# A change to a kernel

A Trainium2 kernel in raw Bass. Each change is traced through the code before it is run; then its result is given, and at the end why.

## The inputs

From the reference program:

~~~python
kernel_name = 'mk_xattn_seq_d2_seqx_r4_a7b5fe'
~~~

The reference program's inputs, by name, type and shape:

~~~text
x: float32 [16, 128, 512]
ctx_2048: float32 [16, 128, 512]
mask_1x1xSxS2_fc1: float32 [1, 1, 128, 128]
mask_Bx1xSxS2_ff1: float32 [16, 1, 128, 128]
mask_BxS2_bf1: bool [16, 128]
L0_xattn_ln1_s: float32 [512]
L0_xattn_ln1_b: float32 [512]
L0_xattn_w_qkv: float32 [512, 1536]
L0_xattn_b_qkv: float32 [1536]
L0_xattn_w_ao: float32 [512, 512]
L0_xattn_b_ao: float32 [512]
L0_xattn_ln2_s: float32 [512]
L0_xattn_ln2_b: float32 [512]
L0_xattn_w_q: float32 [512, 512]
L0_xattn_b_q: float32 [512]
L0_xattn_w_kv: float32 [512, 1024]
L0_xattn_b_kv: float32 [1024]
L0_xattn_w_co: float32 [512, 512]
L0_xattn_b_co: float32 [512]
L0_xattn_ln3_s: float32 [512]
L0_xattn_ln3_b: float32 [512]
L0_xattn_w1: float32 [512, 2048]
L0_xattn_b1: float32 [2048]
L0_xattn_w2: float32 [2048, 512]
L0_xattn_b2: float32 [512]
L1_xattn_Wq: float32 [512, 512]
L1_xattn_Wk: float32 [512, 512]
L1_xattn_Wv: float32 [512, 512]
L1_xattn_Wo: float32 [512, 512]
L1_xattn_ln_gamma: float32 [512]
L1_xattn_ln_beta: float32 [512]
L1_xattn_gate: float32 [1]
~~~

## The kernel

This version passes the check below. Parts that the changes do not touch are left out, as marked.

~~~python
from contextlib import ExitStack
import concourse.bass as bass
from concourse import mybir
NB, T, H = 16, 128, 512
NH, HD = 16, 32
KC = H // 128
GB = 2
GT = GB * T
NG = NB // GB
FF = 4 * H
NPAIR = FF // 256
SLOTS = 8
STG = 4
FIRST, SECOND = "first half", "second half"
EPS = 1e-5
SCALE = float(HD) ** -0.5
GELU_A, GELU_C = 0.044715, 0.7978845608028654
UNITS = {"A": dict(q=0, k=1, v=2, o=3), "B": dict(q=4, k=5, v=6, o=7), "D": dict(k=16, v=17, q=18, o=19)}
W1_UNIT = [8, 10, 12, 14]
W2_UNIT = [9, 11, 13, 15]
COL = dict(ln1_s=0, ln1_b=4, ln2_s=8, ln2_b=12, ln3_s=16, ln3_b=20, lna_s=24, lna_b=28,
           A_q=32, A_k=36, B_q=40, B_k=44, b1=48)
NCOL = 48 + FF // 128
ROW = dict(A_v=0, A_o=1, B_v=2, B_o=3, C_o=4)
ROW_SLOT = dict(A_v=0, A_o=1, B_v=0, B_o=2, C_o=1)
class Mark:
    def __init__(self, counter, value):
        self.counter, self.value = counter, value
class Counter:
    def __init__(self, sem, strides):
        self.sem, self.n, self.strides = sem, 0, strides
class Marks:
    def __init__(self, nc, ctx):
        self.nc, self.ctx = nc, ctx
        self.counters, self.made = [], []
        self.loop = None
        self.waited = {}
    def counter(self, name, attention=0, hidden=0):
        c = Counter(self.ctx.enter_context(self.nc.semaphore(name)), dict(attention=attention, hidden=hidden))
        c.name = name
        self.counters.append(c)
        return c
    def now(self, *counters):
        return [Mark(c, c.n) for c in counters]
    def up(self, instruction, counter, by=1):
        instruction.then_inc(counter.sem, by)
        counter.n += by
        mark = Mark(counter, counter.n)
        if self.loop:
            self.made.append(mark)
        return mark
    def wait(self, engine, *marks):
        for mark in marks:
            if mark is None:
                continue
            c = mark.counter
            key = (engine.engine, c.name)
            if self.waited.get(key, 0) >= mark.value:
                continue
            self.waited[key] = mark.value
            value = mark.value
            if self.loop and c.strides[self.loop[1]]:
                self.moving.add(c.name)
                assert mark.value > 0, c.name
                value = self.loop[0] * c.strides[self.loop[1]] + value
            engine.wait_ge(c.sem, value)
    def run(self, kind, turns, body):
        before = {c.name: c.n for c in self.counters}
        with self.nc.Fori(0, turns) as i:
            self.loop, self.waited, self.made, self.moving = (i, kind), {}, [], set()
            body(i)
        for c in self.counters:
# ... lines 73 to 75 left out
            for mark in self.made:
                if mark.counter is c:
                    mark.value += grown * (turns - 1)
        self.loop, self.waited, self.made = None, {}, []
def build(nc, x, enc, mask_a, mask_b, mask_d, weights, columns, rows, gate, ident_in, out):
    f32, f32r, u8 = mybir.dt.float32, mybir.dt.float32r, mybir.dt.uint8
    ALU, ACT, AX = mybir.AluOpType, mybir.ActivationFunctionType, mybir.AxisListType
    pe, dve, act, pool, sp = nc.tensor, nc.vector, nc.scalar, nc.gpsimd, nc.sync
    ctx = ExitStack()
    with ctx:
        def sb(name, shape, dt=f32):
            return ctx.enter_context(nc.sbuf_tensor(name, shape, dt))
        whi = sb("weights_hi", [128, SLOTS, KC, H], f32r)
        wlo = sb("weights_lo", [128, SLOTS, KC, H], f32r)
        raw = sb("weights_raw", [128, STG, H])
# ... lines 91 to 97 left out
        prob = sb("prob", [128, 2, NH * T])
# ... lines 99 to 101 left out
        msk = sb("mask", [128, 2, T])
        mbias = sb("mask_bias", [128, 2, T])
        mrow = sb("mask_rows", [128, 2, T], u8)
        cols = sb("columns", [128, NCOL])
        brow = sb("bias_rows", [128, 3, H])
        ident = sb("identity", [128, 128])
# ... lines 108 to 111 left out
        negmax = sb("negmax", [128, 2, NH])
        total = sb("total", [128, 2, NH])
        rtotal = sb("rtotal", [128, 2, NH])
        gatec = sb("gate", [128, 2])
        ps = ctx.enter_context(nc.psum_tensor("psum", [128, 8, 512], f32))
        S_BANK = 0
        T_BANK = 4
        U_BANK = 6
        xs = [x] + [nc.dram_tensor(f"stream{n}", (NB * T, H), f32, kind="Internal").ap() for n in (1, 2, 3)] + [out]
        m = Marks(nc, ctx)
        up, wait = m.up, m.wait
        c_first = m.counter("identity_and_columns_loaded")
# ... lines 124 to 127 left out
        c_raw = [m.counter(f"raw{k}_loaded", attention=16) for k in range(STG)]
        c_whi = m.counter("w_hi", attention=4)
        c_wlo = m.counter("w_lo", attention=4)
        c_wld = m.counter("w_lo_by_dve")
        c_lnx = [m.counter(f"ln_tile{t}_loaded", attention=32, hidden=32) for t in range(2)]
# ... lines 133 to 142 left out
        c_rlo = m.counter("raw_fill_lo", attention=4)
        c_res = [m.counter(f"residual{t}_loaded", attention=32, hidden=32) for t in range(2)]
        c_store = [m.counter(f"residual{t}_stored", attention=32, hidden=32) for t in range(2)]
        c_resb = m.counter("residual_plus_bias", attention=4, hidden=4)
        c_mload = [m.counter(f"mask{t}_loaded", attention=32) for t in range(2)]
        c_mb = m.counter("mask_bias_made", attention=4)
        c_mb2 = m.counter("mask_bias_inf", attention=4)
        c_scores = m.counter("scores", attention=4)
        c_masked = m.counter("masked", attention=8)
        c_biased = m.counter("biased", attention=8)
        c_max = m.counter("row_max", attention=8)
        c_exp = m.counter("exps", attention=16)
        c_rt = m.counter("row_sum_inverse", attention=4)
        c_prob = m.counter("probabilities", attention=8)
        c_tr = m.counter("prob_transposed", attention=16)
        c_pta = m.counter("probT_by_act", attention=8)
        c_ptd = m.counter("probT_by_dve", attention=8)
        c_pv = m.counter("prob_times_v", attention=16)
        c_chi = m.counter("ctx_hi", attention=4)
# ... lines 162 to 168 left out
        c_h = m.counter("hidden", hidden=16)
# ... lines 170 to 180 left out
        bank_free = [[] for _ in range(8)]
        at = {}
        def get(key):
            return at.get(key)
        def load_bias_row(name):
            return up(sp.dma_start(brow[:, ROW_SLOT[name], :], rows[ROW[name]:ROW[name] + 1, :].to_broadcast([128, H])), c_const, 16)
        pool.memset(power[:, :], -0.5).then_inc(c_power.sem, 1)
        pool.wait_ge(c_power.sem, 1)
        def fixed(engine):
            if m.loop:
                engine.nop(nofuse=True)
        def load_tile(t, src, row, counter):
            wait(sp, get(("lnx free", t)))
            at["lnx", t] = up(sp.dma_start(lnx[:, t, :], src[bass.ds(row, T), :]), counter[t], 16)
        def load_weight(unit, chunk, buf):
            wait(sp, get(("raw free", buf)))
            at["raw", buf] = up(sp.dma_start(raw[:, buf, :], weights[unit, chunk, :, :]) if isinstance(unit, int)
                                else sp.dma_start(raw[:, buf, :], weights[bass.ds(unit, 1), chunk, :, :].rearrange("a p n -> (a p) n")),
                                c_raw[buf], 16)
        def split_weight(slot, chunk, buf, by=pool, counter=None):
            if isinstance(slot, int):
                dst_hi, dst_lo = whi[:, slot, chunk, :], wlo[:, slot, chunk, :]
            else:
                dst_hi, dst_lo = (w[:, bass.ds(slot, 1), chunk, :].rearrange("p a n -> p (a n)") for w in (whi, wlo))
            free = None if m.loop else get(("slot free", slot))
            wait(act, at["raw", buf], free)
            hi = up(act.activation(dst_hi, raw[:, buf, :], ACT.Copy), c_whi)
            wait(by, hi, at["raw", buf])
            at["w"] = at["w", slot if isinstance(slot, int) else "loop"] = at["raw free", buf] = up(
                by.tensor_tensor(dst_lo, raw[:, buf, :], dst_hi.bitcast(f32), ALU.subtract), counter or c_wlo)
        def statistics():
            for t in range(GB):
                wait(dve, at["lnx", t], get("xhat"))
                a = up(dve.bn_stats(stats[:, t, :], lnx[:, t, :]), c_stat)
            for t in range(GB):
                wait(dve, a)
                fixed(dve)
                b = up(dve.bn_aggr(mv[:, t, :], stats[:, t, :]), c_stat)
            wait(pool, b)
            fixed(pool)
            c = up(pool.tensor_scalar(rstd[:, :], mv[:, :, 1], EPS, None, ALU.add), c_rstd)
            wait(pool, c)
            at["rstd"] = up(pool.tensor_tensor(rstd[:, :], rstd[:, :], power[:, :], ALU.pow), c_rstd)
        def normalise():
            for t in range(GB):
                wait(dve, at["rstd"])
                at["xhat"] = at["tile", t] = up(dve.tensor_scalar(
                    lnx[:, t, :], lnx[:, t, :], mv[:, t, 0:1], rstd[:, t:t + 1], ALU.subtract, ALU.mult), c_xhat)
        def fill_transpose(t, ln):
            wait(pe, at["tile", t] if ln else at["lnx", t], *bank_free[T_BANK + t])
            for c in range(KC):
                last = pe.transpose(ps[:, T_BANK + t, 128 * c:128 * c + 128], lnx[:, t, 128 * c:128 * c + 128], ident[:, :])
            at["ft", t] = up(last, c_ft if ln else c_fr)
        def fill_split(t, ln, buf, ln_name):
            hi, lo = (v[:, buf, :, T * t:T * t + T] for v in (xhi, xlo))
            src = ps[:, T_BANK + t, :].rearrange("p (c n) -> p c n", c=KC)
            free = at.get(("inputs free", buf))
            if ln:
                y = lnx[:, t, :].rearrange("p (c n) -> p c n", c=KC)
                g0, b0 = COL[ln_name + "_s"], COL[ln_name + "_b"]
                wait(act, at["ft", t])
                for c in range(KC):
                    last = act.activation(y[:, c, :], src[:, c, :], ACT.Identity, bias=cols[:, b0 + c:b0 + c + 1],
                                          scale=cols[:, g0 + c:g0 + c + 1])
                done = up(last, c_y)
                bank_free[T_BANK + t] = [done]
                wait(dve, done, free)
                a = up(dve.tensor_copy(hi, y), c_fhi)
                wait(pool, a, free)
                b = up(pool.tensor_tensor(lo, y, hi.bitcast(f32), ALU.subtract), c_flo)
                at["lnx free", t] = b
            else:
                at["lnx free", t] = at["ft", t]
                wait(act, at["ft", t], free)
                a = up(act.activation(hi, src, ACT.Copy), c_rhi)
                wait(dve, a, free)
                b = up(dve.tensor_tensor(lo, src, hi.bitcast(f32), ALU.subtract), c_rlo)
                bank_free[T_BANK + t] = [b]
            at["inputs", buf, t] = b
            at["inputs hi", buf, t] = a
        def project(phase, name, half, g_par, buf, bank, parts=(0, 1)):
            slot = UNITS[phase][name] % SLOTS
            if 0 in parts:
                wait(pe, *[at["inputs", buf, t] for t in (range(GB) if name != "v" else [half])], *bank_free[bank])
            for part in parts:
                if name == "v":
                    tok = slice(T * half, T * half + T)
                    todo = [(c, ps[:, bank, :], a[:, buf, c, tok], w[:, slot, c, :], 3 * c + n)
                            for c in range(2 * part, 2 * part + 2) for n, (a, w) in enumerate(((xhi, whi), (xhi, wlo), (xlo, whi)))]
                else:
                    o = slice(128 * (2 * half + part), 128 * (2 * half + part) + 128)
                    todo = [(c, ps[:, bank, GT * part:GT * part + GT], w[:, slot, c, o], a[:, buf, c, :], 3 * c + n)
                            for c in range(KC) for n, (w, a) in enumerate(((whi, xhi), (whi, xlo), (wlo, xhi)))]
                for c, dst, stationary, moving, n in todo:
                    last = pe.matmul(dst, stationary, moving, start=n == 0, stop=n == 3 * KC - 1)
            if 1 not in parts:
                return
            done = up(last, c_u)
            at["inputs free", buf] = at["slot free", slot] = done
            if name == "v":
                old = get(("v free", g_par))
                if phase == "D":
                    wait(act, done, old)
                    e = up(act.activation(vv[:, g_par, half, :], ps[:, bank, :], ACT.Copy), c_uv)
                else:
                    wait(dve, done, old)
                    e = up(dve.tensor_tensor(vv[:, g_par, half, :], ps[:, bank, :], brow[:, ROW_SLOT[phase + "_v"], :], ALU.add), c_ud)
            else:
                dst = (qT if name == "q" else kT)[:, g_par, 2 * half:2 * half + 2, :]
                wait(act, done, get(("qk free", g_par)))
                if phase == "D":
                    e = up(act.activation(dst, ps[:, bank, :].rearrange("p (c n) -> p c n", c=2), ACT.Copy), c_ua)
                else:
                    col = COL[f"{phase}_{name}"] + 2 * half
                    for k in range(2):
                        last = act.activation(dst[:, k, :], ps[:, bank, GT * k:GT * k + GT], ACT.Identity,
                                              bias=cols[:, col + k:col + k + 1])
                    e = up(last, c_ua)
            at[name, g_par] = e
            bank_free[bank] = [e]
        def unit_list(phase):
            if phase == "A":
                return [("q", 0, None), ("q", 1, None), ("k", 0, None), ("k", 1, None), ("v", 0, None), ("v", 1, None)]
            return [("k", 0, 0), ("k", 1, 0), ("v", 0, 0), ("v", 1, 0), ("q", 0, 1), ("q", 1, 1)]
        def mask_bias(phase, b, par):
            if phase == "B":
                wait(dve, at["mask", par], get(("mask bias free", par)))
                at["mask bias", par] = up(dve.tensor_scalar(mbias[:, par, :], msk[:, par, :], 1.0, 10000.0, ALU.subtract, ALU.mult), c_mb)
            if phase == "D":
                row = mrow[:, par, :]
                wait(dve, at["mask", par], get(("mask bias free", par)))
                a = at["mask free", par] = up(dve.tensor_scalar(mbias[:, par, :], row, 1.0, 3e38, ALU.subtract, ALU.mult), c_mb)
                wait(dve, a)
                at["mask bias", par] = up(dve.tensor_scalar(mbias[:, par, :], mbias[:, par, :], 4.0, None, ALU.mult), c_mb2)
        def period(phase, b, k, prev, cur=True, units=None, fills=(), weight=None, pieces=(), hidden=(), tight=False):
            par, gp, half = k % 2, (k // 2) % 2, k % 2
            pp = 1 - par
            pgp, phalf = ((k - 1) // 2) % 2, (k - 1) % 2
            P, Pp = prob[:, par, :], prob[:, pp, :]
            heads = lambda v: v.rearrange("p (h n) -> p h n", n=T)
            if prev:
                pph, pb = prev
                v_ready = at["v", pgp]
                wait(sp, get(("stored", pp)))
                at["res", pp] = up(sp.dma_start(res[:, pp, :], xs["ABCD".index(pph)][bass.ds(pb * T, T), :]), c_res[pp], 16)
            for t in range(GB if fills else 0):
                src, row, ln_name, buf = fills
                load_tile(t, src, row + t * T, c_lnx if ln_name else c_rawx)
            if weight:
                load_weight(weight[0], weight[2], k % STG)
# ... lines 331 to 334 left out
            def split_piece(n):
                if n < len(pieces):
                    split_weight(pieces[n][0] % SLOTS, pieces[n][1], spare[n % 3])
                    if n + 3 < len(pieces):
                        load_weight(*pieces[n + 3], spare[n])
            def ride(place):
                if place in hidden:
                    hidden[place]()
            if cur:
                wait(pe, at["q", gp], at["k", gp], *(f for j in range(4) for f in bank_free[j]))
                for c in range(KC):
                    for j in range(4):
                        r, tk = slice(32 * j, 32 * j + 32), slice(T * half, T * half + T)
                        last = pe.matmul(ps[:, S_BANK + j, T * c:T * c + T], qT[r, gp, c, tk], kT[r, gp, c, tk], start=True, stop=True)
                scores = up(last, c_scores)
                if half == 1:
                    at["qk free", gp] = scores
                mask_bias(phase, b, par)
                Sps = ps[:, 0:4, :].rearrange("p a n -> p (a n)")
                for h in range(2):
                    s = slice(1024 * h, 1024 * h + 1024)
                    wait(dve, scores, at["mask bias", par if phase != "A" else 0], get(("prob free", par)), const)
                    other = (msk[:, par if phase == "B" else 0, :] if phase != "D" else mbias[:, par, :])
                    at["masked", h] = up(dve.scalar_tensor_tensor(
                        heads(P[:, s]), heads(Sps[:, s]), SCALE, other.unsqueeze(1).to_broadcast([128, 8, T]),
                        ALU.mult, ALU.add if phase == "D" else ALU.mult), c_masked)
                    bank_free[2 * h] = bank_free[2 * h + 1] = [at["masked", h]]
                if phase == "D":
                    at["mask bias free", par] = at["masked", 1]
                if phase != "D":
                    at["mask free", par if phase == "B" else 0] = at["masked", 1]
                if phase != "D":
                    for h in range(2):
                        s = slice(1024 * h, 1024 * h + 1024)
                        wait(pool, at["masked", h], at["mask bias", par if phase == "B" else 0])
                        mb = mbias[:, par if phase == "B" else 0, :]
                        at["masked", h] = up(pool.tensor_tensor(heads(P[:, s]), heads(P[:, s]),
                                                                mb.unsqueeze(1).to_broadcast([128, 8, T]), ALU.add), c_biased)
                    at["mask bias free", par if phase == "B" else 0] = at["masked", 1]
            if cur and phase != "A" and not (isinstance(b, int) and b == NB - 1):
                load_mask(phase, b, k)
            def row_max(h):
                wait(dve, at["masked", h], get(("max free", par)))
                at["max", h] = up(dve.tensor_reduce(negmax[:, par, 8 * h:8 * h + 8], heads(P[:, 1024 * h:1024 * h + 1024]),
                                                    AX.X, ALU.max, negate=True), c_max)
            def exps(q):
                wait(act, at["max", q // 2], at["masked", q // 2], get(("total free", par)))
                for s in range(4 * q, 4 * q + 4):
                    last = act.activation(P[:, T * s:T * s + T], P[:, T * s:T * s + T], ACT.Exp,
                                          bias=negmax[:, par, s:s + 1], accum_out=total[:, par, s:s + 1])
                at["exp"] = up(last, c_exp)
            def unit(n, bank, parts=(0, 1)):
                if units:
                    uph, lst, ugp = units
                    if n >= len(lst) or lst[n] is None:
                        return
                    name, hf, buf = lst[n]
                    project(uph, name, hf, ugp, ugp if buf is None else buf, bank, parts)
            def transpose_prob(c):
                bank = T_BANK + c % 2
                wait(pe, at["prob", pp], *bank_free[bank])
                for j in range(4):
                    last = pe.transpose(ps[:, bank, T * j:T * j + T], Pp[:, T * (4 * j + c):T * (4 * j + c) + T], ident[:, :])
                done = up(last, c_tr)
                if c == KC - 1:
                    at["prob free", pp] = done
                if c % 2 == 0:
                    wait(act, done, get(("probT free", 0)))
                    e = up(act.activation(probT[:, 0, :], ps[:, bank, :], ACT.Copy), c_pta)
                else:
                    wait(dve, done, get(("probT free", 1)))
                    e = up(dve.tensor_copy(probT[:, 1, :], ps[:, bank, :]), c_ptd)
                bank_free[bank] = [e]
                at["probT", c % 2] = e
            def times_v(c):
                wait(pe, at["probT", c % 2], *([v_ready] + bank_free[0] if c == 0 else []))
                for j in range(4):
                    o = (4 * c + j) * HD
                    last = pe.matmul(ps[32 * j:32 * j + 32, 0, T * c:T * c + T], vv[:, pgp, phalf, o:o + HD],
                                     probT[:, c % 2, T * j:T * j + T], start=True, stop=True)
                at["pv"] = at["probT free", c % 2] = up(last, c_pv)
                if c == KC - 1 and phalf == 1:
                    at["v free", pgp] = at["pv"]
            def context_split():
                wait(act, at["pv"], get("ctx free"))
                a = up(act.activation(chi[:, 0, :], ps[:, 0, :], ACT.Copy), c_chi)
                wait(dve, a, get("ctx free"))
                at["ctx"] = up(dve.tensor_tensor(clo[:, 0, :], ps[:, 0, :], chi[:, 0, :].bitcast(f32), ALU.subtract), c_clo)
                bank_free[0] = [at["ctx"]]
# ... lines 424 to 445 left out
            if prev and pph != "D":
                wait(pool, at["res", pp], const)
                resb = up(pool.tensor_tensor(res[:, pp, :], res[:, pp, :], brow[:, ROW_SLOT[pph + "_o"], :], ALU.add), c_resb)
            if normal:
# ... lines 450 to 467 left out
            if not cur:
                split_piece(0)
            if tight or not cur:
                split_piece(1)
            split_piece(2)
            for t in range(GB if fills else 0):
                fill_transpose(t, normal)
                fill_split(t, normal, fills[3], fills[2])
            if cur:
                exps(3)
            split_piece(3)
            if prev:
                ride("before output")
                slot = UNITS[pph]["o"] % SLOTS
                wait(pe, at["ctx"], *bank_free[U_BANK + 1])
                n = 0
                for c in range(KC):
                    cs = slice(T * c, T * c + T)
                    for a, w in ((chi, whi), (chi, wlo), (clo, whi)):
                        last = pe.matmul(ps[:, U_BANK + 1, :], a[:, 0, cs], w[:, slot, c, :], start=n == 0, stop=n == 3 * KC - 1)
# ... lines 488 to 492 left out
                else:
                    wait(dve, done, at["res", pp])
                    e = up(dve.scalar_tensor_tensor(res[:, pp, :], ps[:, U_BANK + 1, :], gatec[:, 1:2], res[:, pp, :],
                                                    ALU.mult, ALU.add), c_x)
                bank_free[U_BANK + 1] = [e]
                wait(sp, e)
                at["stored", pp] = up(sp.dma_start(xs["ABCD".index(pph) + 1][bass.ds(pb * T, T), :], res[:, pp, :]), c_store[pp], 16)
            if cur:
                wait(dve, at["exp"])
                r = up(dve.reciprocal(rtotal[:, par, :], total[:, par, :]), c_rt)
                at["total free", par] = r
                at["max free", par] = at["exp"]
                wait(dve, r)
                for h in range(2):
                    s = slice(1024 * h, 1024 * h + 1024)
                    rb = rtotal[:, par, 8 * h:8 * h + 8].unsqueeze(2).to_broadcast([128, 8, T])
                    at["prob", par] = up(dve.tensor_tensor(heads(P[:, s]), heads(P[:, s]), rb, ALU.mult), c_prob)
            if weight:
                split_weight(weight[1], weight[2], k % STG)
            ride("late")
        def load_mask(phase, b, k):
            p, row = (k + 1) % 2, bass.ds((b + 1) * T, T)
            wait(sp, get(("mask free", p)))
            if phase == "B":
                ins = sp.dma_start(msk[:, p, :], mask_b[row, :])
            else:
                ins = sp.dma_start(mrow[:, p, :], mask_d[:, row].to_broadcast([128, T]))
            at["mask", p] = up(ins, c_mload[p], 16)
        def weight_now(units, chunks=range(KC)):
            todo = [(u, c) for u in units for c in chunks]
            for n, (u, c) in enumerate(todo):
                load_weight(u, c, n % STG)
                split_weight(u % SLOTS, c, n % STG)
        def attention(phase, first_prev, last_units, kv, q, next_kv, weights_from, last_fills, last_steps=({}, {})):
            lst = unit_list(phase)
            def step(b, k, i=None):
                odd = k % 2
                gp_next = (k // 2 + 1) % 2
                fills = ()
                if odd:
                    buf = (k // 2) % 2 if phase == "A" else 0
                    fills = (kv[0], (b - 1 + 2 * GB) * T, kv[1], buf)
                elif phase != "A":
                    fills = (q[0], (b + GB) * T, q[1], 1)
                weight = None
                if weights_from is not None:
                    u = b // 4 if i is None else i + (k == 0)
                    weight = (u + weights_from, u + weights_from % SLOTS, k)
                return dict(units=(phase, lst[3 * odd:3 * odd + 3], gp_next), fills=fills, weight=weight)
# ... lines 542 to 558 left out
            if weights_from is not None:
                for slot in range(weights_from % SLOTS, weights_from % SLOTS + 4):
                    wait(act, get(("slot free", slot)))
                    wait(pool, get(("slot free", slot)))
            def body(i):
                for k in (1, 2, 3, 4):
                    b = i * 4 + k
                    period(phase, b, k % 4, (phase, i * 4 + (k - 1)), **step(b, k % 4, i))
            wait(pe, own)
            m.run("attention", 3, body)
            split_in_loop = at["w"]
# ... lines 570 to 576 left out
            if phase == "A":
                wait(sp, *m.now(c_ud))
                b_v = load_bias_row("B_v")
                wait(dve, b_v)
            for b in (14, 15):
                kw = step(b, b % 4)
                kw["units"], kw["fills"] = (phase, [held], 1) if held and b == 14 else None, last_fills[b - 14]
                if last_units:
                    wait(pe, split_in_loop)
                    kw["units"] = (last_units, unit_list(last_units)[3 * (b - 14):3 * (b - 14) + 3], 0)
                period(phase, b, b % 4, (phase, b - 1), **kw, **last_steps[b - 14], tight=phase != "A")
        hidden_x, hidden_w = (v[:, :, :, :].rearrange("p g c n -> p (g c n)") for v in (qT, kT))
        hx = lambda n: hidden_x[:, 512 * (n % 4):512 * (n % 4) + 512]
        hw = lambda n: hidden_w[:, 512 * (n % 4):512 * (n % 4) + 512]
        def pair(g, gp, jp, cur=True, ahead=1, last=2):
            bank = U_BANK + jp % 2
            if cur:
                slot = W1_UNIT[jp // 2] % SLOTS
                wait(pe, at["inputs", gp, 0], at["inputs", gp, 1], *bank_free[bank], None if m.loop else get(("w", slot)))
                for e in {True: (0, 1), FIRST: (0,), SECOND: (1,)}[cur]:
                    o = slice(128 * (2 * (jp % 2) + e), 128 * (2 * (jp % 2) + e) + 128)
                    n = 0
                    for c in range(KC):
                        for w, a in ((whi, xhi), (whi, xlo), (wlo, xhi)):
                            mm = pe.matmul(ps[:, bank, GT * e:GT * e + GT], w[:, slot, c, o], a[:, gp, c, :],
                                           start=n == 0, stop=n == 3 * KC - 1)
                            n += 1
                if cur is FIRST:
                    return
                h = at["slot free", slot] = at["inputs free", gp] = up(mm, c_h)
            if ahead:
                q = (jp - 1) % 4
                wait(act, at["tanh in", q])
                th = up(act.activation(hw(q), hw(q), ACT.Tanh, scale=GELU_A * GELU_C), c_th)
            if cur:
                wait(act, h, get(("hx free", jp % 4)))
                for e in range(2):
                    col = COL["b1"] + 2 * jp + e
# ... lines 615 to 617 left out
                bank_free[bank] = [x_]
                wait(act, x_, get(("hw free", jp % 4)))
                sq = up(act.activation(hw(jp), hx(jp), ACT.Square), c_sq)
            if ahead:
# ... lines 622 to 624 left out
                gb = jp % 2
                wait(dve, y, get(("gelu free", gb)))
                ghi = up(dve.tensor_scalar(chi[:, gb, :], hw(q), 0.5, None, ALU.mult), c_ghi)
            if cur:
# ... lines 629 to 631 left out
            if ahead:
                wait(dve, ghi, get(("gelu free", gb)))
                at["gelu", gb] = at["hw free", q] = up(dve.scalar_tensor_tensor(
                    clo[:, gb, :], hw(q), 0.5, chi[:, gb, :].bitcast(f32), ALU.mult, ALU.subtract), c_glo)
            if last:
                j2, g2 = (jp - 2) % NPAIR, gp if jp >= 2 else 1 - gp
                slot, gb = W2_UNIT[j2 // 2] % SLOTS, (jp - 1) % 2
                for t in range(GB):
                    acc = 2 * (1 - g2) + t
                    wait(pe, at["gelu ready", gb], *(bank_free[acc] if j2 == 0 else []), None if m.loop else get(("w", slot)))
                    n = 0
                    for e in range(2):
# ... lines 644 to 651 left out
        def mlp_out(g, g2):
            done = at["gelu free", 0]
            for t in range(GB):
                wait(pool, at["res", t])
                rb = up(pool.tensor_tensor(res[:, t, :], res[:, t, :], brow[:, ROW_SLOT["C_o"], :], ALU.add), c_resb)
                wait(dve, done, rb)
                e = up(dve.tensor_tensor(res[:, t, :], ps[:, 2 * (1 - g2) + t, :], res[:, t, :], ALU.add), c_x)
                bank_free[2 * (1 - g2) + t] = [e]
                wait(sp, e)
                at["stored", t] = up(sp.dma_start(xs[3][bass.ds(g * GT + t * T, T), :], res[:, t, :]), c_store[t], 16)
        def mlp_residual(g):
            for t in range(GB):
                wait(sp, at["stored", t])
                at["res", t] = up(sp.dma_start(res[:, t, :], xs[2][bass.ds(g * GT + t * T, T), :]), c_res[t], 16)
        def group(g, gp, fills, start=0, weights=None):
            first = start > 0
            for jp in range(start, NPAIR):
                if jp == 0:
                    mlp_residual(g - 1)
                if jp == start:
                    src, row, ln_name, buf = fills
                    for t in range(GB):
                        load_tile(t, src, row + t * T, c_lnx)
                pair(g, gp, jp)
                if jp == 1 and not first:
                    mlp_out(g - 1, 1 - gp)
                if jp == max(2, start):
                    statistics()
                if jp == max(3, start and start + 1):
                    normalise()
                if jp == max(4, start and start + 2):
                    for t in range(GB):
                        fill_transpose(t, True)
                        fill_split(t, True, buf, ln_name)
                if weights and jp in weights:
                    weight_now([weights[jp]])
        load_tile(0, x, 0, c_lnx)
        first = up(sp.dma_start(ident[:, :], ident_in), c_first, 16)
        load_tile(1, x, T, c_lnx)
        first = up(sp.dma_start(cols[:, :], columns), c_first, 16)
        for c in range(KC):
            at["raw", c] = up(act.dma_start(raw[:, c, :], weights[0, c, :, :]), c_raw[c], 16)
        whole = [up(act.dma_start(prob[:, u - 1, :].rearrange("p (c n) -> p c n", c=KC), weights[u].rearrange("c p n -> p c n")),
                    c_start[u - 1], 16) for u in (1, 2)]
        for dst, src in ((gatec[:, 0:1], gate.to_broadcast([128, 1])), (msk[:, 0, :], mask_a)):
            up(sp.dma_start(dst, src), c_const, 16)
        for name in ("A_v", "A_o", "B_o"):
            const = load_bias_row(name)
        def split_start(unit, by, counter):
            src = prob[:, unit - 1, :].rearrange("p (c n) -> p c n", c=KC)
            for c in range(KC):
                wait(act, whole[unit - 1])
                hi = up(act.activation(whi[:, unit, c, :], src[:, c, :], ACT.Copy), c_whi)
                wait(by, hi, whole[unit - 1])
                at["w"] = at["w", unit] = at["prob free", unit - 1] = up(
                    by.tensor_tensor(wlo[:, unit, c, :], src[:, c, :], whi[:, unit, c, :].bitcast(f32), ALU.subtract), counter)
        wait(act, first)
        wait(pe, first)
        statistics()
        normalise()
        for c in range(KC):
            split_weight(0, c, c, by=dve, counter=c_wld)
        for t in range(GB):
            fill_transpose(t, True)
            fill_split(t, True, 0, "ln1")
        for t in range(GB):
            load_tile(t, x, (GB + t) * T, c_lnx)
        for c in range(KC):
            load_weight(3, c, c)
        wait(dve, const)
        at["mask bias", 0] = up(dve.tensor_scalar(mbias[:, 0, :], msk[:, 0, :], 1.0, 10000.0, ALU.subtract, ALU.mult), c_small)
        statistics()
        split_start(1, pool, c_wlo)
        for n, (name, hf, _) in enumerate(unit_list("A")):
            if (name, hf) == ("k", 0):
                split_start(2, dve, c_wld)
            wait(pe, at["w", UNITS["A"][name]])
            project("A", name, hf, 0, 0, U_BANK + n % 2)
            if (name, hf) == ("q", 0):
                normalise()
            if (name, hf) == ("k", 1):
                for t in range(GB):
                    fill_transpose(t, True)
                    fill_split(t, True, 1, "ln1")
        for c in range(KC):
            split_weight(3, c, c)
        wait(act, const)
        tanh = up(act.activation(gatec[:, 1:2], gatec[:, 0:1], ACT.Tanh), c_small)
        wait(dve, tanh)
        attention("A", None, "B", (x, "ln1"), None, (enc, 0, None, 0), 4, [(xs[1], 0, "ln2", 1), (enc, GT, None, 0)])
        load_mask("B", -1, 3)
        def hidden_first(jp, half):
            if jp in (0, 2) and half is SECOND:
                wait(act, get(("qk free", jp // 2)))
            pair(0, 0, jp, cur=half, ahead=False, last=False)
        def gelu_first():
            hidden_first(1, SECOND)
            pair(0, 0, 1, cur=False, last=False)
        attention("B", ("A", NB - 1), None, (enc, None), (xs[1], "ln2"), (xs[2], 0, "ln3", 0), 8, [(), ()],
                  [dict(hidden={"start": lambda: hidden_first(0, FIRST), "middle": lambda: hidden_first(0, SECOND)},
                        pieces=[(12, c) for c in range(KC)]),
                   dict(hidden={"start": lambda: hidden_first(1, FIRST), "middle": gelu_first},
                        pieces=[(14, c) for c in range(KC)])])
        period("B", NB, 0, ("B", NB - 1), cur=False, pieces=[(13, c) for c in range(KC)],
               hidden={"start": lambda: pair(0, 0, 2, ahead=False, last=False),
                       "middle": lambda: pair(0, 0, 3, ahead=False, last=False),
                       "before output": lambda: pair(0, 0, 2, cur=False, ahead=False)})
        wait(sp, *m.now(c_resb))
        wait(pool, load_bias_row("C_o"))
        at["gelu free", 0] = at["ctx free"]
        pair(0, 0, 2, cur=False, last=False)
        pair(0, 0, 4, ahead=False, last=False)
        pair(0, 0, 3, cur=False)
        pair(0, 0, 4, cur=False)
        group(0, 0, (xs[2], GT, "ln3", 1), start=5, weights={5: 15})
        wait(pe, at["w"])
        at["stored", 0], at["stored", 1] = m.now(*c_store)
        def body(i):
            for k in (1, 2):
                group(i * 2 + k, k % 2, (xs[2], (i * 2 + (k + 1)) * GT, "ln3", (k + 1) % 2))
        m.run("hidden", 3, body)
        group(NG - 1, 1, (enc, 0, "lna", 0), weights={3: 16, 4: 17, 5: 18, 7: 19})
        mlp_residual(NG - 1)
        for t in range(GB):
            load_tile(t, xs[3], t * T, c_rawx)
        def project_first(n):
            name, hf, buf = unit_list("D")[n]
            wait(pe, at["w", UNITS["D"][name] % SLOTS])
            project("D", name, hf, 0, buf, U_BANK + n % 2)
        pair(NG, 0, 0, cur=False)
        project_first(0)
        pair(NG, 0, 1, cur=False, ahead=False)
# ... lines 784 to 793 left out
        for t in range(GB):
            fill_transpose(t, True)
            fill_split(t, True, 0, "lna")
        wait(pe, at["w"])
        attention("D", None, None, (enc, "lna"), (xs[3], None), (), None, [(), ()])
        period("D", NB, 0, ("D", NB - 1), cur=False)
        for p in range(2):
            wait(sp, at["stored", p])
def kernel(x, ctx_2048, mask_1x1xSxS2_fc1, mask_Bx1xSxS2_ff1, mask_BxS2_bf1, **p):
    import numpy as np
# ... lines 804 to 806 left out
    def unit(w, r, c):
        return w[H * r:H * r + H, H * c:H * c + H].reshape(KC, 128, H)
# ... lines 809 to 814 left out
    columns = np.concatenate([v.reshape(-1, 128).T for v in (
        a["ln1_s"], a["ln1_b"], a["ln2_s"], a["ln2_b"], a["ln3_s"], a["ln3_b"], a["L1_ln_gamma"], a["L1_ln_beta"],
        b_qkv[:H], b_qkv[H:2 * H], a["b_q"], b_kv[:H], a["b1"])], axis=1)
# ... lines 818 to 822 left out
        weights=np.stack(blocks), columns=columns, rows=rows, gate=a["L1_gate"].reshape(1, 1),
        ident=np.eye(128, dtype=np.float32))
    nc = bacc.Bacc("TRN2", target_bir_lowering=False, num_devices=1, dynamic_dma_scratch_size=1024)
    arrays = {f"{k}_in": np.ascontiguousarray(v) for k, v in arrays.items()}
    args = [nc.dram_tensor(k, v.shape, mybir.dt.from_np(v.dtype), kind="ExternalInput").ap() for k, v in arrays.items()]
    args.append(nc.dram_tensor("result", (NB * T, H), mybir.dt.float32, kind="ExternalOutput").ap())
# ... lines 829 to 832 left out
~~~

## The check

Each version is built for the chip and then run in the instruction-level simulator with its race detector on. The run must end, and the outputs must be finite and agree with the reference within bounds. A version can fail by a data race, a semaphore race, a deadlock, NaN or inf, wrong values, a read of memory that it has not written, or a refusal by the build. The simulator fills memory that was never written with NaN and refuses most reads of bytes that still belong to an earlier tile.

## Change 1, to the kernel above

~~~diff
--- before.py
+++ after.py
@@ -11,7 +11,7 @@
 NPAIR = FF // 256
 SLOTS = 8
 STG = 4
-FIRST, SECOND = "first half", "second half"
+FIRST, SECOND, OUT = "first half", "second half", "out of PSUM"
 EPS = 1e-5
 SCALE = float(HD) ** -0.5
 GELU_A, GELU_C = 0.044715, 0.7978845608028654
@@ -147,12 +147,12 @@
         c_mload = [m.counter(f"mask{t}_loaded", attention=32) for t in range(2)]
         c_mb = m.counter("mask_bias_made", attention=4)
         c_mb2 = m.counter("mask_bias_inf", attention=4)
-        c_scores = m.counter("scores", attention=4)
+        c_scores = m.counter("scores", attention=8)
         c_masked = m.counter("masked", attention=8)
         c_biased = m.counter("biased", attention=8)
         c_max = m.counter("row_max", attention=8)
         c_exp = m.counter("exps", attention=16)
-        c_rt = m.counter("row_sum_inverse", attention=4)
+        c_rt = m.counter("row_sum_inverse", attention=8)
         c_prob = m.counter("probabilities", attention=8)
         c_tr = m.counter("prob_transposed", attention=16)
         c_pta = m.counter("probT_by_act", attention=8)
@@ -317,7 +317,9 @@
             pp = 1 - par
             pgp, phalf = ((k - 1) // 2) % 2, (k - 1) % 2
             P, Pp = prob[:, par, :], prob[:, pp, :]
-            heads = lambda v: v.rearrange("p (h n) -> p h n", n=T)
+            half_of = lambda v, h: v.rearrange("p (j c n) -> p j c n", j=4, n=T)[:, :, 2 * h:2 * h + 2, :]
+            per_head = lambda v, h: v[:, par, :].rearrange("p (j c) -> p j c", j=4)[:, :, 2 * h:2 * h + 2]
+            over_heads = lambda v: v.unsqueeze(1).unsqueeze(1).to_broadcast([128, 4, 2, T])
             if prev:
                 pph, pb = prev
                 v_ready = at["v", pgp]
@@ -346,43 +348,47 @@
                     for j in range(4):
                         r, tk = slice(32 * j, 32 * j + 32), slice(T * half, T * half + T)
                         last = pe.matmul(ps[:, S_BANK + j, T * c:T * c + T], qT[r, gp, c, tk], kT[r, gp, c, tk], start=True, stop=True)
-                scores = up(last, c_scores)
+                    if c % 2:
+                        at["scores", c // 2] = scores = up(last, c_scores)
                 if half == 1:
                     at["qk free", gp] = scores
                 mask_bias(phase, b, par)
                 Sps = ps[:, 0:4, :].rearrange("p a n -> p (a n)")
                 for h in range(2):
-                    s = slice(1024 * h, 1024 * h + 1024)
-                    wait(dve, scores, at["mask bias", par if phase != "A" else 0], get(("prob free", par)), const)
+                    wait(dve, at["scores", h], at["mask bias", par if phase != "A" else 0], get(("prob free", par)), const)
                     other = (msk[:, par if phase == "B" else 0, :] if phase != "D" else mbias[:, par, :])
                     at["masked", h] = up(dve.scalar_tensor_tensor(
-                        heads(P[:, s]), heads(Sps[:, s]), SCALE, other.unsqueeze(1).to_broadcast([128, 8, T]),
+                        half_of(P, h), half_of(Sps, h), SCALE, over_heads(other),
                         ALU.mult, ALU.add if phase == "D" else ALU.mult), c_masked)
-                    bank_free[2 * h] = bank_free[2 * h + 1] = [at["masked", h]]
+                for j in range(4):
+                    bank_free[j] = [at["masked", 1]]
                 if phase == "D":
                     at["mask bias free", par] = at["masked", 1]
                 if phase != "D":
                     at["mask free", par if phase == "B" else 0] = at["masked", 1]
                 if phase != "D":
                     for h in range(2):
-                        s = slice(1024 * h, 1024 * h + 1024)
                         wait(pool, at["masked", h], at["mask bias", par if phase == "B" else 0])
                         mb = mbias[:, par if phase == "B" else 0, :]
-                        at["masked", h] = up(pool.tensor_tensor(heads(P[:, s]), heads(P[:, s]),
-                                                                mb.unsqueeze(1).to_broadcast([128, 8, T]), ALU.add), c_biased)
+                        at["masked", h] = up(pool.tensor_tensor(half_of(P, h), half_of(P, h), over_heads(mb), ALU.add), c_biased)
                     at["mask bias free", par if phase == "B" else 0] = at["masked", 1]
             if cur and phase != "A" and not (isinstance(b, int) and b == NB - 1):
                 load_mask(phase, b, k)
             def row_max(h):
                 wait(dve, at["masked", h], get(("max free", par)))
-                at["max", h] = up(dve.tensor_reduce(negmax[:, par, 8 * h:8 * h + 8], heads(P[:, 1024 * h:1024 * h + 1024]),
-                                                    AX.X, ALU.max, negate=True), c_max)
+                at["max", h] = up(dve.tensor_reduce(per_head(negmax, h), half_of(P, h), AX.X, ALU.max, negate=True), c_max)
             def exps(q):
                 wait(act, at["max", q // 2], at["masked", q // 2], get(("total free", par)))
-                for s in range(4 * q, 4 * q + 4):
+                for s in range(q, NH, 4):
                     last = act.activation(P[:, T * s:T * s + T], P[:, T * s:T * s + T], ACT.Exp,
                                           bias=negmax[:, par, s:s + 1], accum_out=total[:, par, s:s + 1])
-                at["exp"] = up(last, c_exp)
+                at["exp"] = at["exp", q] = up(last, c_exp)
+            def probabilities(h):
+                wait(dve, at["exp", 2 * h + 1])
+                r = at["total free", par] = up(dve.reciprocal(per_head(rtotal, h), per_head(total, h)), c_rt)
+                wait(dve, r)
+                rb = per_head(rtotal, h).unsqueeze(3).to_broadcast([128, 4, 2, T])
+                at["prob", par, h] = up(dve.tensor_tensor(half_of(P, h), half_of(P, h), rb, ALU.mult), c_prob)
             def unit(n, bank, parts=(0, 1)):
                 if units:
                     uph, lst, ugp = units
@@ -392,7 +398,7 @@
                     project(uph, name, hf, ugp, ugp if buf is None else buf, bank, parts)
             def transpose_prob(c):
                 bank = T_BANK + c % 2
-                wait(pe, at["prob", pp], *bank_free[bank])
+                wait(pe, at["prob", pp, c // 2], *bank_free[bank])
                 for j in range(4):
                     last = pe.transpose(ps[:, bank, T * j:T * j + T], Pp[:, T * (4 * j + c):T * (4 * j + c) + T], ident[:, :])
                 done = up(last, c_tr)
@@ -474,6 +480,7 @@
                 fill_transpose(t, normal)
                 fill_split(t, normal, fills[3], fills[2])
             if cur:
+                probabilities(0)
                 exps(3)
             split_piece(3)
             if prev:
@@ -498,15 +505,8 @@
                 wait(sp, e)
                 at["stored", pp] = up(sp.dma_start(xs["ABCD".index(pph) + 1][bass.ds(pb * T, T), :], res[:, pp, :]), c_store[pp], 16)
             if cur:
-                wait(dve, at["exp"])
-                r = up(dve.reciprocal(rtotal[:, par, :], total[:, par, :]), c_rt)
-                at["total free", par] = r
+                probabilities(1)
                 at["max free", par] = at["exp"]
-                wait(dve, r)
-                for h in range(2):
-                    s = slice(1024 * h, 1024 * h + 1024)
-                    rb = rtotal[:, par, 8 * h:8 * h + 8].unsqueeze(2).to_broadcast([128, 8, T])
-                    at["prob", par] = up(dve.tensor_tensor(heads(P[:, s]), heads(P[:, s]), rb, ALU.mult), c_prob)
             if weight:
                 split_weight(weight[1], weight[2], k % STG)
             ride("late")
@@ -592,8 +592,9 @@
             bank = U_BANK + jp % 2
             if cur:
                 slot = W1_UNIT[jp // 2] % SLOTS
-                wait(pe, at["inputs", gp, 0], at["inputs", gp, 1], *bank_free[bank], None if m.loop else get(("w", slot)))
-                for e in {True: (0, 1), FIRST: (0,), SECOND: (1,)}[cur]:
+                if cur is not OUT:
+                    wait(pe, at["inputs", gp, 0], at["inputs", gp, 1], *bank_free[bank], None if m.loop else get(("w", slot)))
+                for e in {True: (0, 1), FIRST: (0,), SECOND: (1,), OUT: ()}[cur]:
                     o = slice(128 * (2 * (jp % 2) + e), 128 * (2 * (jp % 2) + e) + 128)
                     n = 0
                     for c in range(KC):
@@ -603,7 +604,11 @@
                             n += 1
                 if cur is FIRST:
                     return
-                h = at["slot free", slot] = at["inputs free", gp] = up(mm, c_h)
+                if cur is not OUT:
+                    at["hidden"] = at["slot free", slot] = at["inputs free", gp] = up(mm, c_h)
+                if cur is SECOND:
+                    return
+                h = at["hidden"]
             if ahead:
                 q = (jp - 1) % 4
                 wait(act, at["tanh in", q])
@@ -668,30 +673,30 @@
             for jp in range(start, NPAIR):
                 if jp == 0:
                     mlp_residual(g - 1)
-                if jp == start:
-                    src, row, ln_name, buf = fills
+                src, row, ln_name, buf = fills
+                if jp == 0:
                     for t in range(GB):
                         load_tile(t, src, row + t * T, c_lnx)
                 pair(g, gp, jp)
                 if jp == 1 and not first:
                     mlp_out(g - 1, 1 - gp)
-                if jp == max(2, start):
+                if jp == 2:
                     statistics()
-                if jp == max(3, start and start + 1):
+                if jp == 3:
                     normalise()
-                if jp == max(4, start and start + 2):
+                if jp == max(4, start):
                     for t in range(GB):
                         fill_transpose(t, True)
                         fill_split(t, True, buf, ln_name)
                 if weights and jp in weights:
                     weight_now([weights[jp]])
-        load_tile(0, x, 0, c_lnx)
-        first = up(sp.dma_start(ident[:, :], ident_in), c_first, 16)
-        load_tile(1, x, T, c_lnx)
-        first = up(sp.dma_start(cols[:, :], columns), c_first, 16)
+        for t in range(GB):
+            load_tile(t, x, t * T, c_lnx)
+        for dst, src in ((ident[:, :], ident_in), (cols[:, :], columns)):
+            first = up(sp.dma_start(dst, src), c_first, 16)
         for c in range(KC):
-            at["raw", c] = up(act.dma_start(raw[:, c, :], weights[0, c, :, :]), c_raw[c], 16)
-        whole = [up(act.dma_start(prob[:, u - 1, :].rearrange("p (c n) -> p c n", c=KC), weights[u].rearrange("c p n -> p c n")),
+            load_weight(0, c, c)
+        whole = [up(sp.dma_start(prob[:, u - 1, :].rearrange("p (c n) -> p c n", c=KC), weights[u].rearrange("c p n -> p c n")),
                     c_start[u - 1], 16) for u in (1, 2)]
         for dst, src in ((gatec[:, 0:1], gate.to_broadcast([128, 1])), (msk[:, 0, :], mask_a)):
             up(sp.dma_start(dst, src), c_const, 16)
@@ -708,9 +713,10 @@
         wait(act, first)
         wait(pe, first)
         statistics()
-        normalise()
         for c in range(KC):
             split_weight(0, c, c, by=dve, counter=c_wld)
+            if c == 1:
+                normalise()
         for t in range(GB):
             fill_transpose(t, True)
             fill_split(t, True, 0, "ln1")
@@ -720,14 +726,13 @@
             load_weight(3, c, c)
         wait(dve, const)
         at["mask bias", 0] = up(dve.tensor_scalar(mbias[:, 0, :], msk[:, 0, :], 1.0, 10000.0, ALU.subtract, ALU.mult), c_small)
+        split_start(1, pool, c_wlo)
         statistics()
-        split_start(1, pool, c_wlo)
+        split_start(2, dve, c_wld)
         for n, (name, hf, _) in enumerate(unit_list("A")):
-            if (name, hf) == ("k", 0):
-                split_start(2, dve, c_wld)
             wait(pe, at["w", UNITS["A"][name]])
             project("A", name, hf, 0, 0, U_BANK + n % 2)
-            if (name, hf) == ("q", 0):
+            if (name, hf) == ("q", 1):
                 normalise()
             if (name, hf) == ("k", 1):
                 for t in range(GB):
@@ -741,17 +746,21 @@
         attention("A", None, "B", (x, "ln1"), None, (enc, 0, None, 0), 4, [(xs[1], 0, "ln2", 1), (enc, GT, None, 0)])
         load_mask("B", -1, 3)
         def hidden_first(jp, half):
-            if jp in (0, 2) and half is SECOND:
+            if jp in (0, 2) and half is OUT:
                 wait(act, get(("qk free", jp // 2)))
             pair(0, 0, jp, cur=half, ahead=False, last=False)
         def gelu_first():
-            hidden_first(1, SECOND)
+            hidden_first(1, OUT)
             pair(0, 0, 1, cur=False, last=False)
         attention("B", ("A", NB - 1), None, (enc, None), (xs[1], "ln2"), (xs[2], 0, "ln3", 0), 8, [(), ()],
-                  [dict(hidden={"start": lambda: hidden_first(0, FIRST), "middle": lambda: hidden_first(0, SECOND)},
+                  [dict(hidden={"start": lambda: hidden_first(0, FIRST), "middle": lambda: hidden_first(0, SECOND),
+                                "before output": lambda: hidden_first(0, OUT)},
                         pieces=[(12, c) for c in range(KC)]),
-                   dict(hidden={"start": lambda: hidden_first(1, FIRST), "middle": gelu_first},
+                   dict(hidden={"start": lambda: hidden_first(1, FIRST), "middle": lambda: hidden_first(1, SECOND),
+                                "before output": gelu_first},
                         pieces=[(14, c) for c in range(KC)])])
+        for t in range(GB):
+            load_tile(t, xs[2], GT + t * T, c_lnx)
         period("B", NB, 0, ("B", NB - 1), cur=False, pieces=[(13, c) for c in range(KC)],
                hidden={"start": lambda: pair(0, 0, 2, ahead=False, last=False),
                        "middle": lambda: pair(0, 0, 3, ahead=False, last=False),
@@ -761,7 +770,9 @@
         at["gelu free", 0] = at["ctx free"]
         pair(0, 0, 2, cur=False, last=False)
         pair(0, 0, 4, ahead=False, last=False)
+        statistics()
         pair(0, 0, 3, cur=False)
+        normalise()
         pair(0, 0, 4, cur=False)
         group(0, 0, (xs[2], GT, "ln3", 1), start=5, weights={5: 15})
         wait(pe, at["w"])
~~~

### Trace

1. Hunks, in order.
- `OUT` constant.
- `c_scores` and `c_rt` attention strides go 4→8.
- `heads` is replaced by `half_of`, `per_head`, `over_heads` (views over j, c, n).
- Scores: an increment after c=1 and after c=3; masking per c-pair over PSUM banks 0-3; `bank_free[0..3]`.
- `row_max`, `exps`, new `probabilities`; `prob`, `negmax`, `total`, `rtotal` in new halves; key `("prob", par, h)`.
- `transpose_prob` waits on the half's key.
- `probabilities(0)` before `exps(3)`, `probabilities(1)` at the end.
- `pair` splits off `OUT` (banks 6, 7, `c_h`).
- `group`: tile load and statistics conditions.
- Startup: DMAs from sp, `normalise` and `split_start` moved.
- `hidden_first`/`gelu_first` on three ride places; `load_tile` of `xs[2]`, `statistics`, `normalise` moved ahead of `group(0, ...)`.

2. Counts. A loop turn has four periods. `c_scores` rises at c=1 and c=3: 2×4 = 8, declared 8. `c_rt` rises once per `probabilities(h)`: 2×4 = 8. `c_prob` stays 2×4 = 8, `c_exp` 4×4 = 16, `c_masked` 2×4 = 8, `c_max` 2×4 = 8. `c_h` in `pair`: `FIRST` none, `SECOND` one, `OUT` none, so one per hidden pair as before. The strides agree.

3. Index maps. PSUM bank j, column block c flattens to head slot s = 4j+c. `half_of(P, 0)` covers c in {0,1}, so s = 0,1,4,5,8,9,12,13. `exps(q)` covers s = q, q+4, q+8, q+12, thus c = q, and waits for `at["max", q // 2]`, the right half. `per_head(negmax, h)` has shape [128,4,2], matching the reduction of [128,4,2,128] along X. `transpose_prob(c)` reads 4j+c and waits for half c//2. The values are consistent.

4. Operands. `half_of` has three free dimensions (step 512 count 4, step 128 count 2, step 1 count 128); `over_heads` has steps 0, 0, 1. The Trainium skill's SBUF page describes an operand as step/count pairs in a 4-D layout, and these patterns stay inside the tensor. DVE still takes one PSUM tensor, `Sps`, and Pool touches only SBUF.

5. Scores and masking, for one period. PE issues, for c = 0: banks 0,1,2,3 at columns 0-127; c = 1: the same four banks at 128-255, then `at["scores", 0]`. Next come c = 2 and c = 3: banks 0-3 again, columns 256-511, then `at["scores", 1]`. Each write spans all 128 output partitions, so all four quadrants.

6. DVE side: `wait(dve, at["scores", h], at["mask bias", ...], get(("prob free", par)), const)`. At h = 0 this is base+1 on `c_scores`. Then `scalar_tensor_tensor` reads `half_of(Sps, 0)`: banks 0-3, columns 0-255. Question: does anything hold DVE until PE has finished c = 2,3? `mask bias` comes from DVE itself or from an earlier mask; `prob free` is the earlier transposes of the same `prob` half or, in the first period, Pool's subtraction in `split_start(1, ...)`; `const` is a load. None follows the eight remaining matmuls. `wait` never substitutes a larger value than the mark's, and the `waited` filter only skips waits already covered by older values. The previous `scores` was the c = 3 mark for both h, which did hold DVE.

7. Bytes are disjoint: DVE 0-255, PE 256-511. Banks are not. The Trainium skill's PSUM page says that a TensorE write and a VectorE read in one bank × quadrant at the same time raise `PSUM_COLLISION`, at disjoint columns too, and must be guarded by bank. Here DVE's sweep over banks 0-3 and PE's c = 2,3 writes to banks 0-3 are unordered, in every period with `cur`. In the first, `period("A", 0, ...)`, nothing in the printed waits separates them. This is a bank conflict in all phases.

8. Other direction: the next use of banks 0-3. `bank_free[j] = [at["masked", 1]]` is taken before Pool renames `at["masked", h]`, so it is DVE's last read. `times_v(0)` and the next scores wait on it, which orders those accesses.

9. `probabilities(0)` ahead of `exps(3)`: a cycle? The reciprocal waits for `at["exp", 1]`, issued on act earlier. `exps(3)` then takes `total free` = that reciprocal. The chain is exp 1 → reciprocal → exp 3 → `probabilities(1)`: acyclic. The half-0 multiply writes c 0,1 while act works on c 2,3: disjoint SBUF bytes.

10. `prob free` is the c = 3 transpose in PE order, behind all of c = 0-2. The in-place writes of the next use of this buffer wait for it.

11. `pair` with `OUT`: `h = at["hidden"]` is written by the `SECOND` call of the same jp, as the rides start, middle, before output are in that order. For b = 15 the hidden values lie in bank 7; "before output" precedes `wait(pe, at["ctx"], *bank_free[U_BANK + 1])`, and `pair` sets `bank_free[bank] = [x_]` first, so the output matmuls wait for the copy. Whether a unit in the left-out period lines uses bank 6 or 7 between middle and output cannot be seen. `hidden_first(0, OUT)` has act wait for `qk free` of pair 0 before writing `hx(0)`.

12. Tile loads: `load_tile(t, xs[2], GT + t * T, ...)` reads rows of tiles 2 and 3, stored about twelve periods before; sp has waited for later `stored` marks of the same parity. `lnx free` guards the SBUF side. In `group(0, ..., start=5)` the load, statistics and normalise are skipped, and the fill happens at jp = max(4,5) = 5, after the moved `normalise()`.

13. Startup: `load_weight(0, c, c)` sets `at["raw", c]`, which `split_weight` waits for. `split_start(1)` and `split_start(2)` both precede the first project, and `wait(pe, at["w", ...])` finds its keys. `normalise` for the second pair follows its `statistics`, and precedes the fill at ("k", 1).

14. Weighing: the counts, maps, exponent order and MLP moves hold on the printed lines. The one open access is the DVE read of banks 0-3 after `at["scores", 0]` with PE still writing those banks. It arises in the very first attention period, before anything else could go wrong. The forecast is a PSUM bank conflict reported by the race detector; the residual doubt is whether the detector goes by bank or only by bytes.

Verdict before the run: it fails with a data race (chance of passing: 21 in 100).

### Result

The version was refused by the build.

~~~text
AssertionError: scalar_tensor_tensor: in1 lowers to [[256, 128], [0, 4], [0, 2], [1, 128]], which has 3 free dimensions of more than one element; the compiler back end takes at most two besides the partition dimension (contiguous dimensions merge: slice or rearrange the operand so that they do, or issue one scalar_tensor_tensor per outer index) (the compiler back end: "ScalarTensorTensor instruction requires 2D or 3D inputs")
  line 840, in kernel: build(nc, *args)
  line 746, in build: attention("A", None, "B", (x, "ln1"), None, (enc, 0, None, 0), 4, [(xs[1], 0, "ln2", 1), (enc, GT, None, 0)])
  line 555, in attention: period(phase, 0, 0, first_prev, **step(0, 0))
  line 360, in period: at["masked", h] = up(dve.scalar_tensor_tensor(
~~~

## Trying a fix

The build refuses `in1` of `dve.scalar_tensor_tensor`, in `period` for the first tile of phase A. `over_heads(other)` lowers to [0, 4], [0, 2], [1, 128], three free dimensions, where this instruction takes two. Change 1 set it off: the old mask operand was [0, 8], [1, 128]. Step 4 accepted four-dimensional patterns in general and missed this limit. In `half_of`, c and n are contiguous and merge; the broadcast does not. One instruction per column block c needs only j and n in every operand, and `c_masked` still rises once per half. Step 7's bank conflict is a second fault in this block: c = 2, 3 write banks 0-3 while half 0 is read. Four row tiles need four banks here, so let the read wait for `at["scores", 1]`.

~~~diff
--- before.py
+++ after.py
@@ -356,9 +356,11 @@
                 Sps = ps[:, 0:4, :].rearrange("p a n -> p (a n)")
                 for h in range(2):
-                    wait(dve, at["scores", h], at["mask bias", par if phase != "A" else 0], get(("prob free", par)), const)
+                    wait(dve, at["scores", 1], at["mask bias", par if phase != "A" else 0], get(("prob free", par)), const)
                     other = (msk[:, par if phase == "B" else 0, :] if phase != "D" else mbias[:, par, :])
-                    at["masked", h] = up(dve.scalar_tensor_tensor(
-                        half_of(P, h), half_of(Sps, h), SCALE, over_heads(other),
-                        ALU.mult, ALU.add if phase == "D" else ALU.mult), c_masked)
+                    for c in range(2):
+                        last = dve.scalar_tensor_tensor(
+                            half_of(P, h)[:, :, c, :], half_of(Sps, h)[:, :, c, :], SCALE, other.unsqueeze(1).to_broadcast([128, 4, T]),
+                            ALU.mult, ALU.add if phase == "D" else ALU.mult)
+                    at["masked", h] = up(last, c_masked)
                 for j in range(4):
                     bank_free[j] = [at["masked", 1]]
~~~

Each masking instruction now has j and n as its only free dimensions, and the increment on the second one covers both, as one engine runs them in order. `c_masked` stays at 8 per turn and `c_scores` at 8. Waiting for the later scores mark orders the bank accesses. The remaining risk is the three-dimensional `tensor_tensor` and `tensor_reduce` operands, which the refusal did not reach, and the moved MLP rides beside left-out lines. Chance of passing: 69 in 100.

The patched version passed the check.

The run confirms that the refusal is gone and that the left three-free-dimension `tensor_tensor` and `tensor_reduce` operands build; the patched version was not run on a chip. The patch cures the fault. It gives up masking half 0 while PE writes c = 2, 3, so nothing printed waits on `at["scores", 0]` any more. That wait was not tested alone, so whether the check objects to the earlier one is not proven.

## Why change 1 failed

The deciding rule comes from the build: a `scalar_tensor_tensor` operand keeps at most two free dimensions after merging. Before the change, eight contiguous heads per half gave one head axis. For the second fault the Trainium skill's PSUM page sets the rule: TensorE and VectorE are kept apart by bank and quadrant, not by bytes. A single `scores` mark after all sixteen matmuls did that before.

On a chip. The build refuses this version, so no program exists and nothing reaches a chip.

The trace in hindsight. Step 4 took "these patterns stay inside the tensor" and the general 4-D layout as enough, without asking what `scalar_tensor_tensor` itself accepts. The printed code showed the change of form, from `[128, 8, T]` to `[128, 4, 2, T]`; the exact limit came with the message.

Steps 5 to 7 found a real bank hazard in the printed lines, but no run reached it: the first run stopped at the build, and the patched version no longer has it, since both halves wait for the later mark. Step 14 ranked it first although a refusal by the build precedes any simulation. Its "before anything else could go wrong" was false, its "The one open access" overlooked the operand, and the verdict of a data race was wrong about the kind of failure.

To carry over. When a change gives a `scalar_tensor_tensor` operand an added axis, lower every operand to step and count pairs, merge contiguous ones, and count the free dimensions of more than one element that are left against that instruction's limit of two before judging any ordering.
